# A change to a kernel

A Trainium2 kernel in raw Bass. Each change is traced through the code before it is run; then its result is given, and at the end why.

## The inputs

From the reference program:

~~~python
kernel_name = 'mk_decoder_preln_d1_seqx_r8_2b5367'
~~~

The reference program's inputs, by name, type and shape:

~~~text
x: float32 [16, 64, 512]
ctx_4096: float32 [16, 64, 512]
mask_1x1xSxS2_ff0: float32 [1, 1, 64, 64]
L0_xattn_Wq: float32 [4096, 512]
L0_xattn_Wk: float32 [1024, 512]
L0_xattn_Wv: float32 [1024, 512]
L0_xattn_Wo: float32 [512, 4096]
L0_xattn_q_norm_w: float32 [128]
L0_xattn_k_norm_w: float32 [128]
L0_ffn_gate_w: float32 [16, 512]
L0_ffn_bias: float32 [16]
L0_ffn_Wg: float32 [16, 256, 512]
L0_ffn_Wu: float32 [16, 256, 512]
L0_ffn_Wd: float32 [16, 512, 256]
L0_ffn_Sg: float32 [256, 512]
L0_ffn_Su: float32 [256, 512]
L0_ffn_Sd: float32 [512, 256]
~~~

## The kernel

This version passes the check below. Parts that the changes do not touch are left out, as marked.

~~~python
from contextlib import ExitStack
import concourse.bass as bass
from concourse import mybir
F32 = mybir.dt.float32
F16 = mybir.dt.float16
I32 = mybir.dt.int32
ALU = mybir.AluOpType
ACT = mybir.ActivationFunctionType
AX = mybir.AxisListType
P = 128
B, S, D = 16, 64, 512
T = B * S
NT = T // P
KC = D // P
H, G, HD = 32, 8, 128
HG = H // G
E, I = 16, 256
TOPK = 4
SHARED = E
IC = I // P
SW = 112
TS = 2 * SW
TILES = (T * TOPK + E * (TS - 1)) // TS
NS = 2 * TILES
NTK = NT * TOPK
# ... lines 26 to 29 left out
WS = 64.0
NEG = -1e30
HALF = D // 2
LG = 8
# ... lines 34 to 37 left out
def decoder_kernel(nc, x_half, ctx_t, mask, wq, wkv, wo, qk_norm, gate_t, bias, wgu, wd, h_rows, out):
    with ExitStack() as ctx:
        def sb(name, shape, dt=F32):
            return ctx.enter_context(nc.sbuf_tensor(name, shape, dt))
        def sem(name):
            return ctx.enter_context(nc.semaphore(name))
        ps = ctx.enter_context(nc.psum_tensor("ps", [P, 8, BANK], F32))
        ident = sb("ident", [P, P])
# ... lines 46 to 49 left out
        eps_q = sb("eps_q", [P, 1])
        mask_sb = sb("mask_sb", [P, S])
        norm_sb = sb("norm_sb", [P, 2])
        wqk = sb("wqk", [P, 1])
        gate_st = sb("gate_st", [P, KC, E])
        gate_hi = sb("gate_hi", [P, KC, E], F16)
        gate_lo = sb("gate_lo", [P, KC, E], F16)
# ... lines 57 to 75 left out
        reg_b = sb("reg_b", [P, 4096])
        reg_c = sb("reg_c", [P, 4096])
        xh = reg_x[:, :].rearrange("p (n l) -> p n l", n=B)
        hq = reg_h[:, :].rearrange("p (l n) -> p l n", n=B)
# ... lines 80 to 82 left out
        ctx_st = reg_c[:, :].rearrange("p (k t) -> p k t", k=KC)
# ... lines 84 to 116 left out
        rq = sb("rq", [P, 32])
# ... lines 118 to 122 left out
        wgu_st = [reg[:, 0:2048].rearrange("p (k n) -> p k n", k=KC) for reg in (reg_c, reg_x)]
        wd_st = [reg[:, 2048:3072].rearrange("p (k n) -> p k n", k=IC) for reg in (reg_c, reg_x)]
        wgu_hi, wgu_lo = (wq_hi, wo_hi), (wq_lo, wo_lo)
        wd_hi = [w.rearrange("p (k n) -> p k n", k=IC) for w in (flat(wkv_hi), reg_x[:, 3072:3584].bitcast(F16))]
        wd_lo = [w.rearrange("p (k n) -> p k n", k=IC) for w in (flat(wkv_lo), reg_x[:, 3584:4096].bitcast(F16))]
        z_hi = reg_a[:, 0:1024].bitcast(F16).rearrange("p (c t) -> p c t", c=IC)
        z_lo = reg_a[:, 1024:2048].bitcast(F16).rearrange("p (c t) -> p c t", c=IC)
# ... lines 130 to 136 stand in the diff
            return [region[:, col + i * words:col + (i + 1) * words].bitcast(dt) if dt != F32 else
                    region[:, col + i * words:col + (i + 1) * words] for i in range(2)]
        tz_hi = [w.rearrange("p (c s) -> p c s", c=IC) for w in pair(reg_b, 0, IC * TS, F16)]
        tz_lo = [w.rearrange("p (c s) -> p c s", c=IC) for w in pair(reg_b, IC * TS, IC * TS, F16)]
        tsilu, tz32 = (w.rearrange("p (c s) -> p c s", c=IC) for w in pair(reg_b, 2 * IC * TS, IC * TS))
# ... lines 142 to 148 left out
        sel = sb("sel", [P, NT, E], F16)
        wsum = sb("wsum", [P, NT])
        cw = sb("cw", [P, NT, E])
# ... lines 152 to 157 stand in the diff
        tok_no = sb("tok_no", [P, NT])
        dump_no = sb("dump_no", [P, NS])
        before = sb("before", [P, E, E])
        offs = sb("offs", [P, NT + 1, E])
# ... lines 162 to 174 left out
        need, is_eid, slot, slot_hi, slot_lo, slot_rest, slot_a, slot_b, dump, row_f = carve(
# ... lines 176 to 185 left out
        ctx_in, mask_in, small_in = sem("ctx_in"), sem("mask_in"), sem("small_in")
        wq_in, wkv_in, wo_in = sem("wq_in"), sem("wkv_in"), sem("wo_in")
        wgu_in = [sem(f"wgu_in{i}") for i in range(2)]
        wd_in = [sem(f"wd_in{i}") for i in range(2)]
        zeroed, consts, dve_consts = sem("zeroed"), sem("consts"), sem("dve_consts")
        chain = sem("chain")
        ctx_hi_done, ctx_split = sem("ctx_hi_done"), sem("ctx_split")
        stats1, swapped, var_ready, lnvar_ready, rstd_ready = (
            sem("stats1"), sem("swapped"), sem("var_ready"), sem("lnvar_ready"), sem("rstd_ready"))
        h1_done, x_plus_h = sem("h1_done"), sem("x_plus_h")
        qT1_ps, qT1_done = sem("qT1_ps"), sem("qT1_done")
        gram, s1_shift, e1_done, p1_done = sem("gram"), sem("s1_shift"), sem("e1_done"), sem("p1_done")
        diag_zero, diag_done, h2_done = sem("diag_zero"), sem("diag_done"), sem("h2_done")
        msg, x1_done, x1_moved = sem("msg"), sem("x1_done"), sem("x1_moved")
        h_done, hT_ps, hT_hi_done, hT_split = sem("h_done"), sem("hT_ps"), sem("hT_hi_done"), sem("hT_split")
        wq_hi_done, wq_split = sem("wq_hi_done"), sem("wq_split")
        wkv_hi_done, wkv_split = sem("wkv_hi_done"), sem("wkv_split")
        wo_hi_done, wo_split = sem("wo_hi_done"), sem("wo_split")
        s_ps, q_ps, k_ps, v_ps = sem("s_ps"), sem("q_ps"), sem("k_ps"), sem("v_ps")
        ssq_q_ps, ssq_k_ps, pT_ps, pv_ps, o_ps = (
            sem("ssq_q_ps"), sem("ssq_k_ps"), sem("pT_ps"), sem("pv_ps"), sem("o_ps"))
        q_hi_done, sq32_done, sq_hi_done, sq_split, q_split = (
            sem("q_hi_done"), sem("sq32_done"), sem("sq_hi_done"), sem("sq_split"), sem("q_split"))
        scaled, masked, max_done, shifted, exp_done = (
            sem("scaled"), sem("masked"), sem("max_done"), sem("shifted"), sem("exp_done"))
# ... lines 211 to 217 left out
        ln_q, rq_done, ln_k, rk_done, o_added = (
            sem("ln_q"), sem("rq_done"), sem("ln_k"), sem("rk_done"), sem("o_added"))
        gate_hi_done, gate_split, logits, sig_exp, cw_done = (
            sem("gate_hi_done"), sem("gate_split"), sem("logits"), sem("sig_exp"), sem("cw_done"))
        wgu_hi_done, wgu_split, wd_hi_done, wd_split = (
# ... lines 223 to 226 left out
        numbers, tables, h_stored, cw_stored = sem("numbers"), sem("tables"), sem("h_stored"), sem("cw_stored")
# ... lines 228 to 231 left out
        tT_ps, tT_hi_done, tT_split, cw_slot_done = sem("tT_ps"), sem("tT_hi_done"), sem("tT_split"), sem("cw_slot_done")
        tgu_ps, tsilu_done, tz32_done, tz_hi_done, tz_split = (
            sem("tgu_ps"), sem("tsilu_done"), sem("tz32_done"), sem("tz_hi_done"), sem("tz_split"))
        cw_cmp_done = sem("cw_cmp_done")
        td_ps, y_done = sem("td_ps"), sem("y_done")
        def loaded(r, par):
            return r * 8 + (8 if par else 16)
# ... lines 239 to 250 stand in the diff
        def _(sp):
# ... lines 252 to 257 stand in the diff
            x_pairs = xh.rearrange("p (t b) l -> p t b l", b=2)
            sp.wait_ge(x1_done, 8)
            for half in range(2):
                for b in range(2):
                    sp.dma_start(x_res[b * S:(b + 1) * S, :, half * HALF:(half + 1) * HALF],
                                 x_pairs[half * S:(half + 1) * S, :, b, :]).then_inc(x1_moved, 16)
            with sp.Fori(1, G) as g:
                sp.wait_ge(wq_split, g * KC)
                sp.dma_start(wq_st[:, :, :], wq[g]).then_inc(wq_in, 16)
# ... lines 267 to 278 left out
            def load_expert(n, par):
                e = sp.value_load(eid_int[0:1, bass.ds(n, 1)], min_val=0, max_val=E - 1)
                return (wgu[bass.ds(e, 1), :, :, :].rearrange("o p k n -> p (o k) n"),
                        wd[bass.ds(e, 1), :, :, :].rearrange("o p k n -> p (o k) n"))
            sp.wait_ge(eid_done, 1)
            for r in (1, 2):
                gu_src, d_src = load_expert(r - 1, r % 2)
                if r == 2:
                    sp.wait_ge(wgu_split, KC * (r - 1))
                sp.dma_start(wgu_st[r % 2], gu_src).then_inc(wgu_in[r % 2], 16)
                if r == 2:
                    sp.wait_ge(wd_split, IC * (r - 1))
                sp.dma_start(wd_st[r % 2], d_src).then_inc(wd_in[r % 2], 16)
            for t in range(NT):
                sp.wait_ge(d_added, t + 1)
# ... lines 294 to 307 stand in the diff
            pool.memset(ident[:, :], 0.0).then_inc(zeroed, 1)
            pool.memset(swap[:, :], 0.0).then_inc(zeroed, 1)
# ... lines 310 to 312 left out
            pool.memset(eps_q[:, :], 4096.0 * HD * EPS).then_inc(consts, 1)
# ... lines 314 to 410 left out
            def gather(r, par, copies):
                pool.tensor_copy(from_now[0:SW, par, :], from_row[0:SW, bass.ds((r - 1) * 2, 2)]).then_inc(now, 1)
                pool.wait_ge(now, copies)
                pool.nop(nofuse=True)
                for h in range(2):
                    pool.indirect_dma_start(h_slot[par][0:SW, h, :], None, h_rows, bass.IndirectOffsetOnAxis(
                        ap=from_now[0:SW, par, h:h + 1], axis=0)).then_inc(gathered[par], 16)
            def scatter(r, par, n, copies):
# ... lines 419 to 422 left out
                pool.tensor_copy(to_now[0:SW, par, :], to_row[0:SW, bass.ds((r - 1) * 2, 2)]).then_inc(now, 1)
# ... lines 424 to 426 left out
                pool.nop(nofuse=True)
                for h in range(2):
# ... lines 429 to 440 stand in the diff
                    scatter(r - 2, par, n - 2, ahead + r - 2)
                for c in range(IC):
                    pool.wait_ge(tz_hi_done, 2 * (r - 1) + c + 1)
                    pool.tensor_tensor(tz_lo[par][:, c, :], tz32[:, c, :], tz_hi[par][:, c, :],
# ... lines 445 to 451 stand in the diff
                scatter(r, r % 2, r, TILES + r)
# ... lines 453 to 459 stand in the diff
            act.dma_start(gate_st[:, :, :], gate_t.rearrange("p (k e) -> p k e", k=KC)).then_inc(small_in, 16)
            act.dma_start(bias_sb[:, :], bias).then_inc(small_in, 16)
            def ln_rstd(count, n):
                act.wait_ge(var_ready, count)
                act.activation(lnvar[:, n], lnvar[:, n], ACT.Ln, bias=eps_ln[:, :]).then_inc(lnvar_ready, 1)
# ... lines 465 to 487 stand in the diff
            def first_qT(t):
                act.wait_ge(qT1_ps, t + 1)
                act.activation(qT1[:, 4 * t:4 * t + 4, :], ps[:, 4 + t % 4, :].rearrange("p (j c) -> p j c", c=P),
                               ACT.Copy).then_inc(qT1_done, 1)
            def first_diag(b):
                act.wait_ge(p1_done, b + 1)
                act.wait_ge(diag_zero, 4)
                for k in range(4):
# ... lines 496 to 511 stand in the diff
                               ACT.Copy).then_inc(hT_hi_done, 1)
            def q_parts(p, u):
# ... lines 514 to 516 left out
                act.activation(q_hi[:, j // 2, 8 * th:8 * th + 8, j % 2, :],
                               bank.rearrange("p (b s) -> p b s", s=S), ACT.Copy).then_inc(q_hi_done, 1)
# ... lines 519 to 528 left out
            def probs_hi(i, t):
                act.wait_ge(pT_ps, ev(i, NT, t))
                act.activation(pT_hi[:, t, :], ps[:, 6 + t % 2, 0:256], ACT.Copy).then_inc(pT_hi_done, 1)
            def heads_hi(i, t):
                act.wait_ge(pv_ps, ev(i, NT, t))
                act.activation(o_hi[:, :, t, :, :].rearrange("p h b s -> p b h s"),
                               ps[:, 0:2, 0:256].rearrange("p b (h s) -> p b h s", s=S),
                               ACT.Copy).then_inc(o_hi_done, 1)
# ... lines 537 to 542 left out
            def k_scale(p, th):
                act.wait_ge(ssq_k_ps, ev(p, 2, th))
                act.activation(rk[:, th, :], ps[:, 4 + th, :], ACT.Ln, scale=1.0 / (16 * HD),
                               bias=eps_ln[:, :]).then_inc(ln_k, 1)
                act.wait_ge(ln_k, ev(p, 2, th))
                act.activation(rk[:, th, :], rk[:, th, :], ACT.Exp, scale=-0.5).then_inc(rk_done, 1)
            def k_hi_part(p, th):
                act.wait_ge(k_norm, ev(p, 2, th))
# ... lines 551 to 557 stand in the diff
                act.wait_ge(v_ps, ev(p, 2, th))
                act.activation(v_hi[:, 4 * th:4 * th + 4, :], ps[:, bank, :].rearrange("p (t d) -> p t d", d=HD),
                               ACT.Copy).then_inc(v_hi_done, 1)
            def expert_weights_hi(r, par, c):
                if c == 0:
                    act.wait_ge(wgu_in[par], loaded(r, par))
                act.activation(wgu_hi[par][:, c, :], wgu_st[par][:, c, :], ACT.Copy, scale=WS).then_inc(wgu_hi_done, 1)
# ... lines 565 to 568 left out
            def iteration(i, att, proj, split):
                p = i + 1
                for k in range(8):
# ... lines 572 to 575 left out
                    if att and (4 <= k if proj else k < 4):
                        if k % 4 == 0:
                            act.wait_ge(wo_in, 16 * i + 16)
                            if not proj:
# ... lines 580 to 597 stand in the diff
                    if split and t < KC:
                        if t == 0:
                            act.wait_ge(wq_in, 16 * (i + 3))
                        wq_chunk(t)
                    if att and proj and t in (3, 4):
# ... lines 603 to 615 left out
                if split:
                    act.wait_ge(wkv_in, 16 * (i + 3))
                    wkv_chunk(0)
                    wkv_chunk(1)
            def third_norm(t):
# ... lines 621 to 632 stand in the diff
            iteration(-1, False, True, True)
            with act.Fori(0, G - 2) as i:
                iteration(i, True, True, True)
            iteration(G - 2, True, True, False)
# ... lines 637 to 641 left out
            act.activation(score[:, :, :], ps[:, 7, 0:NT * E].rearrange("p (t e) -> p t e", e=E), ACT.Exp,
                           scale=-1.0 / WS).then_inc(sig_exp, 1)
# ... lines 644 to 667 left out
            def weighted(r, par, n, h):
# ... lines 669 to 673 left out
                act.activation(y[par][0:SW, h, :], ps[0:SW, 6 + h, :], ACT.Copy,
                               scale=cw_slot[0:SW, par, h:h + 1]).then_inc(y_done, 1)
            def step(r, par, n):
                more = n < TILES
# ... lines 678 to 705 left out
        def _(dve):
            steps = [0]
            def then(ins):
# ... lines 709 to 719 stand in the diff
                for n in range(B):
                    last = dve.bn_aggr(mv[:, n, :], bnst[:, n, :])
# ... lines 722 to 740 left out
            for n in range(B):
                dve.tensor_scalar(hq[:, :, n], xh[:, n, :], mean[:, n:n + 1], rstd[:, n:n + 1],
                                  ALU.subtract, ALU.mult).then_inc(h1_done, 1)
            def wq_lo_chunk(c):
                dve.scalar_tensor_tensor(wq_lo[:, c, :], wq_st[:, c, :], WS, wq_hi[:, c, :],
                                         ALU.mult, ALU.subtract).then_inc(wq_split, 1)
# ... lines 747 to 763 stand in the diff
                then(dve.tensor_tensor(blocks, ps[:, b, :].rearrange("p (j m) -> p j m", m=32),
                                       blockmask[:, :].unsqueeze(1).to_broadcast([P, 16, 32]), ALU.add))
                then(dve.tensor_reduce(smx[:, b, :], blocks, AX.X, ALU.max))
                dve.tensor_tensor(blocks, blocks, smx[:, b, :].unsqueeze(2).to_broadcast([P, 16, 32]),
                                  ALU.subtract).then_inc(s1_shift, 1)
            def first_probs(b):
                blocks = e1[:, b, :].rearrange("p (j m) -> p j m", m=32)
                dve.wait_ge(e1_done, b + 1)
                then(dve.tensor_reduce(ssum[:, b, :], blocks, AX.X, ALU.add))
# ... lines 773 to 783 stand in the diff
                dve.wait_ge(msg, u + 1)
                part = xl[:, 32 * u:32 * u + 32, :]
                last = dve.tensor_tensor(part, part, ps[:, (u + 4) % 8, :].rearrange("p (l n) -> p l n", n=B),
                                         ALU.add).then_inc(x1_done, 1)
            dve.wait_ge(x1_done, 8)
# ... lines 789 to 792 left out
            def transposed_lo(base, t, bank):
                dve.wait_ge(hT_hi_done, base + t + 1)
                dve.tensor_tensor(hT_lo[:, :, t * P:(t + 1) * P], ps[:, bank, :].rearrange("p (k c) -> p k c", c=P),
                                  hT_hi[:, :, t * P:(t + 1) * P], ALU.subtract).then_inc(hT_split, 1)
            def v_lo_part(p, th, bank):
# ... lines 798 to 814 stand in the diff
                dve.wait_ge(sq32_done, ev(p, 8, u))
                dve.tensor_tensor(q_lo[:, j // 2, 8 * th:8 * th + 8, j % 2, :],
                                  ps[:, 4 + u % 2, :].rearrange("p (b s) -> p b s", s=S),
                                  q_hi[:, j // 2, 8 * th:8 * th + 8, j % 2, :], ALU.subtract).then_inc(q_split, 1)
            def scale_scores(i, b):
                dve.wait_ge(s_ps, ev(i, 4, b))
                if b == 0:
                    dve.wait_ge(rq_done, i + 1)
                dve.tensor_tensor(prob[:, b, :].rearrange("p (g k) -> p g k", k=S),
                                  ps[:, b, :].rearrange("p (g k) -> p g k", k=S),
                                  rq[:, 8 * b:8 * b + 8].unsqueeze(2).to_broadcast([P, 8, S]),
                                  ALU.mult).then_inc(scaled, 1)
            def row_max(i, b):
                dve.wait_ge(masked, ev(i, 4, b))
                dve.tensor_reduce(rowmax[:, b, :], prob[:, b, :].rearrange("p (g k) -> p g k", k=S),
                                  AX.X, ALU.max).then_inc(max_done, 1)
            def normalise(i, b):
                t = prob[:, b, :].rearrange("p (g k) -> p g k", k=S)
                dve.wait_ge(exp_done, ev(i, 4, b))
                dve.tensor_reduce(rowsum[:, b, :], t, AX.X, ALU.add).then_inc(sum_done, 1)
                dve.wait_ge(sum_done, ev(i, 4, b))
                dve.reciprocal(rowinv[:, b, :], rowsum[:, b, :]).then_inc(inv_done, 1)
                dve.wait_ge(inv_done, ev(i, 4, b))
                dve.tensor_tensor(t, t, rowinv[:, b, :].unsqueeze(2).to_broadcast([P, 8, S]),
                                  ALU.mult).then_inc(prob_done, 1)
            def probs_lo(i, t):
                dve.wait_ge(pT_hi_done, ev(i, NT, t))
                dve.tensor_tensor(pT_lo[:, t, :], ps[:, 6 + t % 2, 0:256], pT_hi[:, t, :],
                                  ALU.subtract).then_inc(pT_split, 1)
            def heads_lo(i, t):
                dve.wait_ge(o_hi_done, ev(i, NT, t))
                dve.tensor_tensor(o_lo[:, :, t, :, :].rearrange("p h b s -> p b h s"),
                                  ps[:, 0:2, 0:256].rearrange("p b (h s) -> p b h s", s=S),
                                  o_hi[:, :, t, :, :].rearrange("p h b s -> p b h s"),
                                  ALU.subtract).then_inc(o_split, 1)
# ... lines 850 to 877 left out
            def third_norm(t):
                dve.wait_ge(rstd_ready, 3 + t)
                dve.tensor_scalar(h_tok[:, t, :], x_res[:, t, :], mv[:, t, 0:1], rstd[:, t:t + 1],
                                  ALU.subtract, ALU.mult).then_inc(h_done, 1)
            def wo_lo_chunk(i, c):
                dve.wait_ge(wo_hi_done, ev(i, HG, c))
                dve.scalar_tensor_tensor(wo_lo[:, c, :], wo_st[:, c, :], WS, wo_hi[:, c, :],
                                         ALU.mult, ALU.subtract).then_inc(wo_split, 1)
            def iteration(i, att, proj, split):
                p = i + 1
# ... lines 888 to 908 stand in the diff
                for t in range(NT if att or split else 0):
                    if att and t >= 1:
                        add_output(i, t - 1)
                        if not proj:
# ... lines 913 to 918 stand in the diff
                        dve.wait_ge(wq_hi_done, ev(i + 2, KC, t - 2))
                        wq_lo_chunk(t - 2)
                    if att and proj and t in (5, 6):
# ... lines 922 to 1015 left out
            then(dve.scalar_tensor_tensor(slot_rest[:, :], slot_hi[:, :], -float(HI8 * SW), slot[:, :],
                                          ALU.mult, ALU.add))
            then(dve.tensor_tensor(lo_cmp, slot_rest[:, :].unsqueeze(2).to_broadcast([P, NTK, HI8 - 1]),
                                   lo_steps[:, :].unsqueeze(1).to_broadcast([P, NTK, HI8 - 1]), ALU.is_ge))
            then(dve.tensor_reduce(slot_lo[:, :], lo_cmp, AX.X, ALU.add))
# ... lines 1021 to 1034 stand in the diff
                dve.scalar_tensor_tensor(x_res[:, t, :], ps[:, t % 4, :], 1.0 / WS, x_res[:, t, :],
                                         ALU.mult, ALU.add).then_inc(d_added, 1)
# ... lines 1037 to 1051 left out
            def slots_lo(r, par):
                for j in range(2):
                    dve.wait_ge(tT_hi_done, 2 * (r - 1) + j + 1)
                    dve.tensor_tensor(tT_lo[par][:, 2 * j:2 * j + 2, :],
                                      ps[:, 4 + j, 0:2 * TS].rearrange("p (k s) -> p k s", k=2),
                                      tT_hi[par][:, 2 * j:2 * j + 2, :], ALU.subtract).then_inc(tT_split, 1)
            def gated_up(r, n, c):
                dve.wait_ge(tsilu_done, 2 * (r - 1) + c + 1)
                if n >= 2:
                    dve.wait_ge(tz_split, 2 * (r - 2) + c + 1)
                dve.scalar_tensor_tensor(tz32[:, c, :], ps[:, c, 256:256 + TS], 1.0 / WS, tsilu[:, c, :],
                                         ALU.mult, ALU.mult).then_inc(tz32_done, 1)
            def slot_weights(r, par, n):
                if n >= 3:
                    dve.wait_ge(y_done, 2 * (r - 2))
                dve.wait_ge(gathered[par], slots_read(r, par))
                dve.tensor_tensor(cw_cmp[0:SW, par, :, :], h_slot[par][0:SW, :, D:HROW],
                                  is_eid[0:SW, bass.ds(r - 1, 1), :].to_broadcast([SW, 2, E]),
                                  ALU.mult).then_inc(cw_cmp_done, 1)
                dve.wait_ge(cw_cmp_done, r)
                dve.tensor_reduce(cw_slot[0:SW, par, :], cw_cmp[0:SW, par, :, :], AX.X, ALU.add).then_inc(cw_slot_done, 1)
            def step(r, par, n):
# ... lines 1074 to 1079 stand in the diff
                if more:
                    expert_weights_lo(r + 1, 1 - par, 2)
                    expert_weights_lo(r + 1, 1 - par, 3)
# ... lines 1083 to 1090 stand in the diff
        @block.tensor
        def _(pe):
            def product(dst, terms, chunks):
                n = len(terms) * len(chunks)
# ... lines 1095 to 1103 left out
            pe.wait_ge(stats1, 1)
            pe.matmul(ps[:, 7, 0:2 * B], swap[:, :], mv[:, :, :].rearrange("p n s -> p (n s)"),
# ... lines 1106 to 1111 stand in the diff
                    for j in range(16):
                        for k in range(4):
                            l0 = LG * (16 * jh + j) + 2 * k
                            q2 = hq[rows, l0:l0 + 2, :].rearrange("p l n -> p (l n)")
# ... lines 1116 to 1129 stand in the diff
                if jh == 1:
                    pe.wait_ge(s1_shift, 4)
# ... lines 1132 to 1138 left out
            def transpose_rows(t):
                pe.wait_ge(h2_done, 2 * t + 2)
                if t >= 4:
                    pe.wait_ge(hT_split, t - 3)
                cols = ps[:, t % 4, :].rearrange("p (h k b c) -> p k b h c", h=2, k=2, b=2)
                for b in range(2):
                    for k in range(2):
                        last = pe.transpose(cols[:, k, b, :, :], h2[:, 2 * t + b, k * P:(k + 1) * P], ident[:, :])
                last.then_inc(hT_ps, 1)
# ... lines 1148 to 1154 left out
            def scores(i, b):
# ... lines 1156 to 1158 left out
                for t in range(2):
                    for m in range(2):
                        for r in range(2):
                            n = 2 * (2 * b + t) + r
                            col = ((t * 2 + m) * 2 + r) * S
# ... lines 1164 to 1190 left out
            def project_v(p, th, bank):
                for t in range(4 * th, 4 * th + 4):
                    rows = slice(t * P, (t + 1) * P)
                    last = product(ps[:, bank, (t % 4) * HD:(t % 4 + 1) * HD],
                                   parts(lambda c: ctx_hi[:, c, rows], lambda c: ctx_lo[:, c, rows],
                                         lambda c: wkv_hi[:, c, HD:2 * HD], lambda c: wkv_lo[:, c, HD:2 * HD]),
                                   range(KC))
                last.then_inc(v_ps, 1)
            def sum_q_squares(p):
                pe.wait_ge(sq_split, 8 * p + 8)
                for t in range(NT):
                    for m in range(2):
# ... lines 1203 to 1209 stand in the diff
            def sum_k_squares(p, th):
                pe.wait_ge(ksq_split, ev(p, 2, th))
                pe.matmul(ps[:, 4 + th, :], ones[:, :], ksq_hi[:, th, :], start=True, stop=False)
                pe.matmul(ps[:, 4 + th, :], ones[:, :], ksq_lo[:, th, :], start=False, stop=True).then_inc(ssq_k_ps, 1)
            def transpose_probs(i, t):
# ... lines 1215 to 1219 left out
                for m in range(2):
                    col = ((t % 2) * 2 + m) * P
# ... lines 1222 to 1235 left out
            def output(i, t):
# ... lines 1237 to 1241 left out
                product(ps[:, 2 + t % 2, :],
# ... lines 1243 to 1245 left out
                        range(HG)).then_inc(o_ps, 1)
            def iteration(i, att, proj, first=False):
                p = i + 1
                if att:
                    for b in range(4):
                        if not first and b >= 2:
                            pe.wait_ge(o_added, i * NT + (b - 3))
                        scores(i, b)
                if proj:
                    for u in range(8):
                        if u < 2:
                            if att:
# ... lines 1258 to 1261 left out
                        project_q(p, u)
                    if att:
# ... lines 1264 to 1274 stand in the diff
                        sum_k_squares(p, 0)
                        sum_k_squares(p, 1)
                    heads_out(i, 0)
                    for t in range(NT):
# ... lines 1279 to 1282 left out
                        if proj and t >= 6:
                            pe.wait_ge(ln_k, ev(p, 2, t - 6))
# ... lines 1285 to 1305 stand in the diff
            with pe.Fori(1, G - 1) as i:
                iteration(i, True, True)
            iteration(G - 1, True, False)
            transpose_tokens(NT - 3, 4 + (NT - 3) % 2)
            transpose_tokens(NT - 2, 4 + (NT - 2) % 2)
            def shared_unit(u):
                if u == 0:
                    pe.wait_ge(wgu_split, KC)
# ... lines 1314 to 1400 left out
            def step(r, par, n):
                if n < TILES:
                    transpose_slots(r + 1, 1 - par, n + 1)
                if n == 1:
                    pe.wait_ge(d_added, NT)
                gate_up(r, par, n)
                if n >= 2:
                    down(r - 1, 1 - par, n - 1)
# ... lines 1409 to 1447 left out
~~~

## The check

Each version is built for the chip and then run in the instruction-level simulator with its race detector on. The run must end, and the outputs must be finite and agree with the reference within bounds. A version can fail by a data race, a semaphore race, a deadlock, NaN or inf, wrong values, a read of memory that it has not written, or a refusal by the build. The simulator fills memory that was never written with NaN and refuses most reads of bytes that still belong to an earlier tile.

## Change 1, to the kernel above

~~~diff
--- before.py
+++ after.py
@@ -130,7 +130,6 @@
         silu = reg_a[:, 2048:3072].rearrange("p (u n) -> p u n", u=2)
         z32 = reg_a[:, 3072:4096].rearrange("p (u n) -> p u n", u=2)
         on_b = reg_b[:, 0:NTK * SW // 2].bitcast(F16).rearrange("p (c s) -> p c s", s=SW)
-        on_a = reg_b[:, 2048:2048 + NTK * NS // 2].bitcast(F16).rearrange("p (c s) -> p c s", s=NS)
         on_tok = flat(wq_st)[:, 0:NTK * NS // 2].bitcast(F16).rearrange("p (c s) -> p c s", s=NS)
         def pair(region, col, n, dt=F32):
             words = n if dt == F32 else n // 2
@@ -152,6 +151,7 @@
         below = sb("below", [P, P], F16)
         row_no = sb("row_no", [P, 1])
         count_up = sb("count_up", [P, P])
+        count16 = sb("count16", [P, P], F16)
         tile_steps = sb("tile_steps", [P, NJT])
         hi_steps = sb("hi_steps", [P, HI8])
         lo_steps = sb("lo_steps", [P, HI8 - 1])
@@ -239,12 +239,13 @@
         def slots_read(r, par):
             return r * 16 + (16 if par else 0)
         def rounds(eng, step):
-            for r in range(1, 5):
+            first, last = 4, 4 + (TILES - 3 - 4) // 2 * 2
+            for r in range(1, first + 1):
                 step(r, r % 2, r)
-            with eng.Fori(2, TILES // 2 - 1) as m:
-                step(2 * m + 1, 1, 5)
-                step(2 * m + 2, 0, 6)
-            for r in (TILES - 1, TILES):
+            with eng.Fori(first // 2, last // 2) as m:
+                step(2 * m + 1, 1, first + 1)
+                step(2 * m + 2, 0, first + 2)
+            for r in range(last + 1, TILES + 1):
                 step(r, r % 2, r)
         block = ctx.enter_context(nc.Block())
         @block.sync
@@ -252,6 +253,7 @@
             xh_d = x_half.rearrange("p (n l) -> p n l", n=B)
             for j in range(4):
                 sp.dma_start(xh[:, 4 * j:4 * j + 4, :], xh_d[:, 4 * j:4 * j + 4, :]).then_inc(x_in[j], 16)
+            sp.dma_start(ctx_st, ctx_t.rearrange("p (k t) -> p k t", k=KC)).then_inc(ctx_in, 16)
             sp.dma_start(wq_st[:, :, :], wq[0]).then_inc(wq_in, 16)
             sp.dma_start(wkv_st[:, :, :], wkv[0]).then_inc(wkv_in, 16)
             sp.dma_start(wo_st[:, :, :], wo[0]).then_inc(wo_in, 16)
@@ -294,14 +296,17 @@
                 sp.dma_start(out[t * P:(t + 1) * P, :], x_res[:, t, :]).then_inc(stored, 16)
             for i in range(2):
                 sp.dma_start(out[T + i * SW:T + (i + 1) * SW, :], x_res[0:SW, i, :]).then_inc(stored, 16)
+            def load_round(r, par):
+                gu_src, d_src = load_expert(r - 1, par)
+                sp.wait_ge(wgu_split, (r - 1) * KC)
+                sp.dma_start(wgu_st[par], gu_src).then_inc(wgu_in[par], 16)
+                sp.wait_ge(wd_split, (r - 1) * IC)
+                sp.dma_start(wd_st[par], d_src).then_inc(wd_in[par], 16)
             with sp.Fori(1, TILES // 2) as m:
-                for par in (1, 0):
-                    r = 2 * m + (1 if par else 2)
-                    gu_src, d_src = load_expert(r - 1, par)
-                    sp.wait_ge(wgu_split, (r - 1) * KC)
-                    sp.dma_start(wgu_st[par], gu_src).then_inc(wgu_in[par], 16)
-                    sp.wait_ge(wd_split, (r - 1) * IC)
-                    sp.dma_start(wd_st[par], d_src).then_inc(wd_in[par], 16)
+                load_round(2 * m + 1, 1)
+                load_round(2 * m + 2, 0)
+            if TILES % 2:
+                load_round(TILES, 1)
             sp.wait_ge(scattered, 2 * 16 * TILES)
         @block.gpsimd
         def _(pool):
@@ -429,12 +434,12 @@
                     pool.indirect_dma_start(out, bass.IndirectOffsetOnAxis(ap=to_now[0:SW, par, h:h + 1], axis=0),
                                             y[par][0:SW, h, :], None, compute_op=ALU.add).then_inc(scattered, 16)
             def step(r, par, n):
-                ahead = r + 2
-                if n <= TILES - 2:
-                    pool.wait_ge(tT_ps, 2 * r)
-                    pool.wait_ge(cw_cmp_done, r)
+                ahead = r + 3
+                if n <= TILES - 3:
+                    pool.wait_ge(tT_ps, 2 * r + 2)
+                    pool.wait_ge(cw_cmp_done, r + 1)
                     pool.nop(nofuse=True)
-                    gather(ahead, par, ahead + (r - 3 if n >= 3 else 0))
+                    gather(ahead, 1 - par, ahead + (r - 3 if n >= 3 else 0))
                 else:
                     ahead = TILES
                 if n >= 3:
@@ -445,7 +450,10 @@
                                        ALU.subtract).then_inc(tz_split, 1)
             pool.wait_ge(rows_done, 1)
             pool.wait_ge(h_stored, 32)
-            for r in (1, 2):
+            for r in (1, 2, 3):
+                if r == 3:
+                    pool.wait_ge(tT_ps, 2)
+                    pool.wait_ge(cw_cmp_done, 1)
                 gather(r, r % 2, r)
             rounds(pool, step)
             for r in (TILES - 1, TILES):
@@ -453,7 +461,6 @@
         @block.scalar
         def _(act):
             act.preload_act_table_set("natural_log_exp_and_others")
-            act.dma_start(ctx_st, ctx_t.rearrange("p (k t) -> p k t", k=KC)).then_inc(ctx_in, 16)
             act.dma_start(mask_sb[0:S, :], mask).then_inc(mask_in, 16)
             act.dma_start(mask_sb[S:P, :], mask).then_inc(mask_in, 16)
             act.dma_start(norm_sb[:, :], qk_norm).then_inc(small_in, 16)
@@ -465,23 +472,15 @@
                 act.wait_ge(lnvar_ready, count)
                 act.activation(rstd[:, n], lnvar[:, n], ACT.Exp, scale=-0.5).then_inc(rstd_ready, 1)
             act.wait_ge(consts, 14)
+            ln_rstd(1, slice(0, B))
             act.wait_ge(ctx_in, 16)
             for c in range(KC):
                 act.activation(ctx_hi[:, c, :], ctx_st[:, c, :], ACT.Copy).then_inc(ctx_hi_done, 1)
-            ln_rstd(1, slice(0, B))
             def wq_chunk(c, first=False):
                 act.activation(wq_hi[:, c, :], wq_st[:, c, :], ACT.Copy, scale=WS).then_inc(wq_hi_done, 1)
             def wkv_chunk(c):
                 act.activation(wkv_hi[:, 2 * c:2 * c + 2, :], wkv_st[:, 2 * c:2 * c + 2, :], ACT.Copy,
                                scale=WS).then_inc(wkv_hi_done, 1)
-            act.wait_ge(wq_in, 16)
-            for c in range(KC):
-                wq_chunk(c)
-            act.wait_ge(wkv_in, 16)
-            for c in range(2):
-                wkv_chunk(c)
-            act.wait_ge(small_in, 48)
-            act.activation(gate_hi[:, :, :], gate_st[:, :, :], ACT.Copy, scale=WS).then_inc(gate_hi_done, 1)
             def first_exp(b):
                 act.wait_ge(s1_shift, b + 1)
                 act.activation(e1[:, b, :], e1[:, b, :], ACT.Exp, scale=float(S) ** -0.5).then_inc(e1_done, 1)
@@ -496,16 +495,21 @@
                     rows = slice(32 * k, 32 * k + 32)
                     act.activation(p1_diag[b][rows, :, rows], p1T[rows, b, :].rearrange("p (j m) -> p j m", m=32),
                                    ACT.Copy).then_inc(diag_done, 1)
-            for b in range(3):
+            for t in range(8):
+                first_qT(t)
+            first_exp(0)
+            for b in range(1, 4):
                 first_exp(b)
-            for t in range(4):
-                first_qT(t)
-            first_exp(3)
-            first_diag(0)
-            for t in range(4, 8):
-                first_qT(t)
-            for b in range(1, 4):
-                first_diag(b)
+                first_diag(b - 1)
+            act.wait_ge(wq_in, 16)
+            for c in range(KC):
+                wq_chunk(c)
+            act.wait_ge(wkv_in, 16)
+            for c in range(2):
+                wkv_chunk(c)
+            act.wait_ge(small_in, 48)
+            act.activation(gate_hi[:, :, :], gate_st[:, :, :], ACT.Copy, scale=WS).then_inc(gate_hi_done, 1)
+            first_diag(3)
             def transposed_hi(base, t, bank):
                 act.wait_ge(hT_ps, base + t + 1)
                 act.activation(hT_hi[:, :, t * P:(t + 1) * P], ps[:, bank, :].rearrange("p (k c) -> p k c", c=P),
@@ -551,7 +555,7 @@
                 act.activation(k_hi[:, th * BANK:(th + 1) * BANK], k32[:, th, :], ACT.Copy).then_inc(k_hi_done, 1)
             def q_rms(p):
                 act.wait_ge(ssq_q_ps, p + 1)
-                act.activation(rq[:, :], ps[:, 6, 0:32], ACT.Ln, scale=WS * WS / 16, bias=eps_q[:, :]).then_inc(ln_q, 1)
+                act.activation(rq[:, :], ps[:, 3, 0:32], ACT.Ln, scale=WS * WS / 16, bias=eps_q[:, :]).then_inc(ln_q, 1)
                 act.wait_ge(ln_q, p + 1)
                 act.activation(rq[:, :], rq[:, :], ACT.Exp, scale=-0.5).then_inc(rq_done, 1)
             def v_hi_part(p, th, bank):
@@ -580,18 +584,22 @@
                                 act.wait_ge(s_ps, ev(i, 4, 3))
                         act.activation(wo_hi[:, k % 4, :], wo_st[:, k % 4, :], ACT.Copy,
                                        scale=WS).then_inc(wo_hi_done, 1)
+                    if att and not proj and k == 2:
+                        probs_hi(i, 0)
+                        probs_hi(i, 1)
+                    if att and not proj and k == 4:
+                        heads_hi(i, 0)
                 if att and proj:
                     k_parts(p, 0)
                     k_parts(p, 1)
                 if proj:
                     q_rms(p)
-                if att:
+                if att and proj:
                     probs_hi(i, 0)
                     probs_hi(i, 1)
-                    if proj:
-                        k_scale(p, 0)
-                        k_scale(p, 1)
                     heads_hi(i, 0)
+                    k_scale(p, 0)
+                    k_scale(p, 1)
                 for t in range(NT if att or split else 0):
                     if att and t + 2 < NT:
                         probs_hi(i, t + 2)
@@ -621,12 +629,16 @@
                 ln_rstd(3 + t, slice(t, t + 1))
             k_parts(0, 0)
             k_parts(0, 1)
+            ln_rstd(2, slice(0, B))
             v_hi_part(0, 0, 6)
+            for t in range(2):
+                transposed_hi(0, t, t % 4)
             v_hi_part(0, 1, 7)
-            ln_rstd(2, slice(0, B))
             k_scale(0, 0)
+            for t in range(2, 5):
+                transposed_hi(0, t, t % 4)
             k_scale(0, 1)
-            for t in range(NT):
+            for t in range(5, NT):
                 transposed_hi(0, t, t % 4)
             k_hi_part(0, 0)
             k_hi_part(0, 1)
@@ -709,11 +721,6 @@
                 steps[0] += 1
                 ins.then_inc(chain, 1)
                 dve.wait_ge(chain, steps[0])
-            dve.wait_ge(numbers, 7)
-            dve.tensor_scalar(below[:, :], count_up[:, :], row_no[:, 0:1], None, ALU.is_gt)
-            dve.tensor_tensor(before[:, :, :], count_up[:, 0:E].unsqueeze(1).to_broadcast([P, E, E]),
-                              count_up[:, 0:E].unsqueeze(2).to_broadcast([P, E, E]), ALU.is_lt)
-            then(dve.memset(offs[:, 0, :], 0.0))
             def half_rows(n):
                 return dve.bn_stats(bnst[:, n, :], xh[:, n, :])
             def joined():
@@ -747,17 +754,6 @@
             def wkv_lo_chunk(c):
                 dve.scalar_tensor_tensor(wkv_lo[:, 2 * c:2 * c + 2, :], wkv_st[:, 2 * c:2 * c + 2, :], WS,
                                          wkv_hi[:, 2 * c:2 * c + 2, :], ALU.mult, ALU.subtract).then_inc(wkv_split, 1)
-            for c in range(KC):
-                dve.wait_ge(wq_hi_done, c + 1)
-                wq_lo_chunk(c)
-            for c in range(2):
-                dve.wait_ge(wkv_hi_done, c + 1)
-                wkv_lo_chunk(c)
-            dve.wait_ge(gate_hi_done, 1)
-            dve.scalar_tensor_tensor(gate_lo[:, :, :], gate_st[:, :, :], WS, gate_hi[:, :, :],
-                                     ALU.mult, ALU.subtract).then_inc(gate_split, 1)
-            dve.wait_ge(small_in, 48)
-            dve.tensor_tensor(wqk[:, :], norm_sb[:, 0:1], norm_sb[:, 1:2], ALU.mult).then_inc(dve_consts, 1)
             def first_shift(b):
                 dve.wait_ge(gram, b + 1)
                 blocks = e1[:, b, :].rearrange("p (j m) -> p j m", m=32)
@@ -773,11 +769,28 @@
                 then(dve.reciprocal(sinv[:, b, :], ssum[:, b, :]))
                 then(dve.tensor_tensor(blocks, blocks, sinv[:, b, :].unsqueeze(2).to_broadcast([P, 16, 32]), ALU.mult))
                 dve.transpose(p1T[:, b, :], e1[:, b, :]).then_inc(p1_done, 1)
+            dve.wait_ge(numbers, 7)
+            dve.tensor_copy(count16[:, :], count_up[:, :])
+            dve.tensor_scalar(below[:, :], count_up[:, :], row_no[:, 0:1], None, ALU.is_gt)
+            dve.tensor_tensor(before[:, :, :], count_up[:, 0:E].unsqueeze(1).to_broadcast([P, E, E]),
+                              count_up[:, 0:E].unsqueeze(2).to_broadcast([P, E, E]), ALU.is_lt)
+            then(dve.memset(offs[:, 0, :], 0.0))
             first_shift(0)
             for b in range(1, 4):
                 first_shift(b)
                 first_probs(b - 1)
             first_probs(3)
+            for c in range(KC):
+                dve.wait_ge(wq_hi_done, c + 1)
+                wq_lo_chunk(c)
+            for c in range(2):
+                dve.wait_ge(wkv_hi_done, c + 1)
+                wkv_lo_chunk(c)
+            dve.wait_ge(gate_hi_done, 1)
+            dve.scalar_tensor_tensor(gate_lo[:, :, :], gate_st[:, :, :], WS, gate_hi[:, :, :],
+                                     ALU.mult, ALU.subtract).then_inc(gate_split, 1)
+            dve.wait_ge(small_in, 48)
+            dve.tensor_tensor(wqk[:, :], norm_sb[:, 0:1], norm_sb[:, 1:2], ALU.mult).then_inc(dve_consts, 1)
             dve.wait_ge(x_plus_h, 4)
             xl = xh.rearrange("p n l -> p l n")
             for u in range(8):
@@ -798,17 +811,15 @@
                 dve.wait_ge(v_hi_done, ev(p, 2, th))
                 dve.tensor_tensor(v_lo[:, 4 * th:4 * th + 4, :], ps[:, bank, :].rearrange("p (t d) -> p t d", d=HD),
                                   v_hi[:, 4 * th:4 * th + 4, :], ALU.subtract).then_inc(v_split, 1)
-            v_lo_part(0, 0, 6)
-            v_lo_part(0, 1, 7)
             row_scales(2, 0)
             dve.wait_ge(rstd_ready, 2)
             for n in range(B):
                 dve.tensor_scalar(h2[:, n, :], xh[:, n, :], mean[:, n:n + 1], rstd[:, n:n + 1],
                                   ALU.subtract, ALU.mult).then_inc(h2_done, 1)
-                if n % 2 == 1 and n >= 5:
-                    transposed_lo(0, n // 2 - 2, (n // 2 - 2) % 4)
-            for t in range(NT - 2, NT):
+            for t in range(NT):
                 transposed_lo(0, t, t % 4)
+            v_lo_part(0, 0, 6)
+            v_lo_part(0, 1, 7)
             def q_lo_part(p, u):
                 j, th = u // 2, u % 2
                 dve.wait_ge(q_hi_done, ev(p, 8, u))
@@ -888,21 +899,34 @@
                 if att and proj:
                     for b in range(4):
                         scale_scores(i, b)
-                for k in range(8):
-                    if att and proj and k < 2:
+                for k in range(8 if proj else 0):
+                    if att and k < 2:
                         row_max(i, 2 * k)
                         row_max(i, 2 * k + 1)
-                    if att and not proj and k < 4:
-                        scale_scores(i, k)
-                    if att and not proj and 1 <= k < 5:
-                        row_max(i, k - 1)
-                    if proj:
-                        q_lo_part(p, k)
+                    q_lo_part(p, k)
                     if att and 2 <= k < 6:
                         normalise(i, k - 2)
                     if att and k >= 4:
                         wo_lo_chunk(i, k - 4)
-                if att:
+                if not proj:
+                    scale_scores(i, 0)
+                    scale_scores(i, 1)
+                    row_max(i, 0)
+                    scale_scores(i, 2)
+                    row_max(i, 1)
+                    wo_lo_chunk(i, 0)
+                    normalise(i, 0)
+                    scale_scores(i, 3)
+                    row_max(i, 2)
+                    probs_lo(i, 0)
+                    probs_lo(i, 1)
+                    normalise(i, 1)
+                    for c in range(1, HG):
+                        wo_lo_chunk(i, c)
+                    row_max(i, 3)
+                    heads_lo(i, 0)
+                    normalise(i, 2)
+                elif att:
                     probs_lo(i, 0)
                     probs_lo(i, 1)
                     heads_lo(i, 0)
@@ -913,6 +937,8 @@
                             third_stats(t - 1)
                     if att and t + 2 < NT:
                         probs_lo(i, t + 2)
+                    if not proj and t == 0:
+                        normalise(i, 3)
                     if att and proj and t in (1, 2):
                         key_norm(p, t - 1)
                     if split and 2 <= t < 2 + KC:
@@ -1021,14 +1047,11 @@
             dve.scalar_tensor_tensor(slot_a[:, :], slot_hi[:, :], float(HI8), slot_lo[:, :], ALU.mult, ALU.add)
             then(dve.scalar_tensor_tensor(slot_b[:, :], slot_lo[:, :], -float(SW), slot_rest[:, :], ALU.mult, ALU.add))
             shared_z(2)
-            dve.tensor_tensor(on_a, slot_a[:, :].unsqueeze(2).to_broadcast([P, NTK, NS]),
-                              count_up[:, 0:NS].unsqueeze(1).to_broadcast([P, NTK, NS]), ALU.is_equal)
-            then(dve.tensor_tensor(on_b, slot_b[:, :].unsqueeze(2).to_broadcast([P, NTK, SW]),
-                                   count_up[:, 0:SW].unsqueeze(1).to_broadcast([P, NTK, SW]), ALU.is_equal))
             shared_z(3)
-            for t in range(NT):
-                ks = slice(t * TOPK, (t + 1) * TOPK)
-                last = dve.tensor_scalar(on_tok[:, ks, :], on_a[:, ks, :], tok_no[:, t:t + 1], None, ALU.mult)
+            for c in range(NTK):
+                dve.tensor_scalar(on_tok[:, c, :], count16[:, 0:NS], slot_a[:, c:c + 1], tok_no[:, c // TOPK:c // TOPK + 1],
+                                  ALU.is_equal, ALU.mult)
+                last = dve.tensor_scalar(on_b[:, c, :], count16[:, 0:SW], slot_b[:, c:c + 1], None, ALU.is_equal)
             last.then_inc(onehots, 1)
             def shared_add(t):
                 dve.wait_ge(d_ps, t + 1)
@@ -1074,6 +1097,7 @@
                 more = n < TILES
                 if more:
                     slots_lo(r + 1, 1 - par)
+                    slot_weights(r + 1, 1 - par, n + 1)
                     expert_weights_lo(r + 1, 1 - par, 0)
                     expert_weights_lo(r + 1, 1 - par, 1)
                 gated_up(r, n, 0)
@@ -1083,8 +1107,6 @@
                 gated_up(r, n, 1)
                 for c in range(IC):
                     down_weights_lo(r, par, c)
-                if more:
-                    slot_weights(r + 1, 1 - par, n + 1)
             slots_lo(1, 1)
             slot_weights(1, 1, 1)
             rounds(dve, step)
@@ -1106,6 +1128,14 @@
                       start=True, stop=True).then_inc(swapped, 1)
             pe.wait_ge(h1_done, B)
             pe.wait_ge(var_ready, 1)
+            for t in range(8):
+                if t >= 4:
+                    pe.wait_ge(qT1_done, t - 3)
+                for j in range(4):
+                    l0 = LG * (4 * t + j)
+                    last = pe.transpose(ps[:, 4 + t % 4, j * P:(j + 1) * P],
+                                        hq[:, l0:l0 + LG, :].rearrange("p l n -> p (l n)"), ident[:, :])
+                last.then_inc(qT1_ps, 1)
             for jh in range(2):
                 for half in range(2):
                     rows = slice(half * S, half * S + S)
@@ -1116,14 +1146,6 @@
                             last = pe.matmul(ps[32 * k:32 * k + 32, 2 * jh + half, 32 * j:32 * j + 32], q2, q2,
                                              start=True, stop=True)
                     last.then_inc(gram, 1)
-            for t in range(8):
-                if t >= 4:
-                    pe.wait_ge(qT1_done, t - 3)
-                for j in range(4):
-                    l0 = LG * (4 * t + j)
-                    last = pe.transpose(ps[:, 4 + t % 4, j * P:(j + 1) * P],
-                                        hq[:, l0:l0 + LG, :].rearrange("p l n -> p (l n)"), ident[:, :])
-                last.then_inc(qT1_ps, 1)
             pe.wait_ge(qT1_done, 8)
             for jh in range(2):
                 pe.wait_ge(diag_done, 8 * jh + 8)
@@ -1203,7 +1225,7 @@
                         for r in range(2):
                             col = (t * 2 + m) * 2 + r
                             for n, part in enumerate((sq_hi, sq_lo)):
-                                last = pe.matmul(ps[:, 6, col:col + 1],
+                                last = pe.matmul(ps[:, 3, col:col + 1],
                                                  part[:, m, 2 * t + r, :, :].rearrange("p h s -> p (h s)"),
                                                  ones[:, 0:1], start=(n == 0), stop=(n == 1))
                 last.then_inc(ssq_q_ps, 1)
@@ -1264,11 +1286,11 @@
                         for th in range(2):
                             pe.wait_ge(q_split, ev(p, 8, 6 + th))
                             project_k(p, th)
+                        pe.wait_ge(scaled, 4 * i + 4)
                     else:
                         pe.wait_ge(v_split, 2)
                     sum_q_squares(p)
                 if att:
-                    pe.wait_ge(ln_q, G if not proj else p + 1)
                     transpose_probs(i, 0)
                     transpose_probs(i, 1)
                     if proj:
@@ -1285,21 +1307,24 @@
                             project_v(p, t - 6, t - 2)
                         if not proj and t >= 3:
                             transpose_tokens(t - 3, 4 + (t - 3) % 2)
+                        if proj and t == 1:
+                            pe.wait_ge(ln_q, p + 1)
                         output(i, t)
             pe.wait_ge(ctx_split, KC)
             for th in range(2):
                 pe.wait_ge(x1_done, th + 1)
                 project_k(0, th)
-            for th in range(2):
-                pe.wait_ge(x1_done, th + 3)
-                project_v(0, th, 6 + th)
             pe.wait_ge(stats1, 2)
             pe.matmul(ps[:, 0, 0:2 * B], swap[:, :], mv[:, :, :].rearrange("p n s -> p (n s)"),
                       start=True, stop=True).then_inc(swapped, 1)
+            for th in range(2):
+                project_v(0, th, 6 + th)
+            pe.wait_ge(var_ready, 2)
+            transpose_rows(0)
+            transpose_rows(1)
             sum_k_squares(0, 0)
             sum_k_squares(0, 1)
-            pe.wait_ge(var_ready, 2)
-            for t in range(NT):
+            for t in range(2, NT):
                 transpose_rows(t)
             iteration(-1, False, True)
             iteration(0, True, True, first=True)
~~~

### Trace

1. Hunks in order.
- `on_a` removed; `count16` (F16, 256 B per partition) added.
- `rounds`: loop bounds recomputed. SP: `ctx_st` load moved here from ACT; `load_round` factored out.
- Pool: gathers run three tiles ahead (`h_slot`, `from_now`, `now`, `gathered`).
- ACT start: `ln_rstd(1)` ahead of the ctx split; all `first_qT` first; `wq`/`wkv`/gate splits after the exps.
- `q_rms` and `sum_q_squares`: bank 6 becomes bank 3.
- ACT and DVE last attention iteration reordered; ACT, DVE and PE second-norm phase reordered.
- DVE: constants moved, `on_tok`/`on_b` built per column, `slot_weights` moved up in `step`.
- PE: qT1 transposes before gram; x1_done waits on v dropped; `scaled` wait added; `ln_q` wait moved to output `t == 1`.

2. Rounds. T=1024, TS=224, so TILES=(4096+3568)//224=34. `last` = 4+(27//2)*2 = 30. Static 1..4, loop m=2..15 covers 5..30, static 31..34. Every tile runs once. In the loop n=5 or 6 and r ≤ 30, so the gather reaches at most 33; static r=31 gathers 34; r=32 gathers none. The count is right.

3. Pool `now` counts. Three opening gathers give 3. At step r, gathers number r+3 and scatters so far r-3: `ahead + (r - 3)`. Step 5: 8+2=10. The scatter then expects `ahead + r - 2`, step 5: 11. Late steps use TILES. Consistent.

4. Does the gather of r+3 overwrite tile r+1 early, or confuse a `gathered` wait? Same parity, but `tT_ps >= 2*r + 2` and `cw_cmp_done >= r + 1` put it after both readers of r+1, which had passed their `gathered` waits. The opening r=3 waits 2 and 1. This closes.

5. Could `slot_weights(r+1)` ahead of `gated_up(r)` lock? It waits `y_done >= 2*(r-1)`. PE `down(r-1)` follows `gate_up(r)`, and its inputs come from step r-1. The danger is ACT doing tile r's z before tile r-1's `weighted`; that order stands in lines 678-705, left out. Undecided.

6. SP: `load_round` visits 3..34 with the same waits; TILES is even, so no extra load. `ctx_st` has the same semaphore and amount on the new queue.

7. Opening phase. PE transposes fill banks 4..7 after `var_ready >= 1`, which closes the statistics in bank 7; t=4..7 wait `qT1_done`. Gram fills banks 0..3. ACT drains all eight qT1 first, so PE proceeds. DVE `first_shift(1)` precedes `first_probs(0)`; ACT `first_exp(1)` precedes `first_diag(0)`; no cycle. `first_diag(3)` waits `p1_done` 4, issued before DVE's weight splits. Whether `ln_rstd(1)` ahead of the ctx split meets a DVE wait on ctx depends on lines 722-740, left out.

8. Second norm. `project_v` lost `x1_done th + 3`, but PE now waits `stats1 >= 2` first, and DVE reaches that after `dve.wait_ge(x1_done, 8)`. Bank 0 is guarded from the swap read by `var_ready >= 2`. `transpose_rows(4)` needs `hT_split` 1; ACT handles t=0,1 before `k_scale(0, 0)`, whose sums PE issues after rows 0 and 1. No cycle there.

9. One-hots. `count16` is written by DVE long before, with chain waits between; integers to 127 are exact in F16; scalars are F32 `[P,1]`. `slot_a` and `slot_b` are behind a `then`. `last` is the final DVE write, so `onehots` covers the set. Closed.

10. Bank 3 as the home of the q square sums. Writer: `pe.matmul(ps[:, 3, col:col + 1], ...)`, then `ssq_q_ps`. Reader: ACT `ps[:, 3, 0:32]`, then `ln_q`. Earlier users: scores b=3 (bank b, as `scale_scores` reads `ps[:, b, :]`) and transposed rows.
In iteration i ≥ 0 with proj, `scaled >= 4*i+4` closes the scores read. In iteration -1, `v_split >= 2` follows all `transposed_lo` on DVE, so rows 3 and 7 are read.

11. Later writers of bank 3. Within iteration i, `output(i, 1)` writes bank 2+1=3, after the new `ln_q >= p + 1`. For middle i=3, `scores(4, 3)` comes after that wait (`ln_q` 5) from iteration 3, so the Ln for p=4 is finished. For the last, i=7, iteration 6 waited `ln_q` 8. Steady state closes.

12. First trip: iteration -1 has `att` False, so no output loop body and no `ln_q` wait. It ends with `sum_q_squares(0)` into bank 3. The next PE code is `iteration(0, True, True, first=True)`, whose scores loop skips `o_added` because `not first` is false. `scores(0, 3)` then writes bank 3. What makes PE wait for ACT's Ln over `ps[:, 3, 0:32]`?

13. Candidates. The `ln_q` wait in iteration 0 is at output `t == 1` and asks for 2, after the scores. `scaled >= 4` also comes after all four scores. `sq_split` 8 and `q_split` precede the sum or come from `q_hi`, both before the Ln. K parts for p=0 are made by `k_hi_part(0, ·)`, ahead of `iteration(-1, ...)` on ACT, so a wait on them implies nothing about `q_rms(0)`. DVE's `rq_done` wait sits in `scale_scores`, whose increment PE does not need before score 3. Three lines of `scores` (1156-1158) are left out; its natural inputs, q and k parts, do not cover the Ln. Before the change bank 6 was next written by transposed probabilities, behind the `ln_q` wait; the move dropped that cover on the first trip.

14. Consequence: PE writing and ACT reading the same bank and columns, with no printed order between them. The Trainium skill's PSUM page says TensorE writing a bank × quadrant while ScalarE reads it is a collision the hardware does not arbitrate. Scores 0..2 give ACT time, but time is no ordering for a race detector.

15. Last attention iteration: DVE and ACT now interleave probabilities with weight splits; `probs_hi(i, 0)` after k=2 needs the first exp on ACT earlier, in lines 572-575, left out. It would be met after iteration 0 anyway.

16. Weighing. The gather, `rounds`, one-hot and norm changes close. The moved `slot_weights` and the reordered last iteration rest on unseen ACT order. The bank 3 reuse between iterations -1 and 0 has no printed ordering and is met early, so the forecast is a data race between `q_rms(0)` and `scores(0, 3)`; only an unseen wait in `scores` would close it.

Verdict before the run: it fails with a data race (chance of passing: 30 in 100).

### Result

The version failed with a data race.

~~~text
PsumBankConflict: PSUM bank conflict (core 0): PE WRITE(ps) and the earlier Activation READ(ps) both use PSUM bank 3, partitions 0-31, and nothing orders them: the earlier instruction is Activation instruction #95 and engine PE is only synchronized with Activation instructions through #94.
Prior Instruction I-954 : ACT Activation wait:S[ssq_q_ps]>=1 out=[dt.float32@rq_set:[[32, 128], [1, 32]]] in=[dt.float32@ps_set+1536:[[4096, 128], [1, 32]], dt.float32@eps_q_set:[[1, 128], [1, 1]], 256, 0] func=ActivationFunctionType.Ln  update:S[ln_q]++1
Current Instruction I-3920 :  PE Matmult out=[dt.float32@ps_set+1536:[[4096, 128], [1, 64]]] in=[dt.float16@k_hi_set+768:[[1024, 128], [1, 64]], dt.float16@reg_a_set+1536:[[8192, 128], [1, 128]]] start_tensor_calc=True stop_tensor_calc=False tile_size=(128, 128) tile_position=(0, 0) 
~~~

## Trying a fix

Steps 12 and 13 found it. I-954 is `q_rms(0)`'s Ln, Activation #95; I-3920 is `scores(0, 3)`'s matmul at offset 1536, bank 3; PE is synchronized only through #94. The first trip needs `ln_q` 1 before that score; later trips already have their `output` wait.

~~~diff
--- before.py
+++ after.py
@@ -1271,4 +1271,6 @@
                 if att:
                     for b in range(4):
+                        if first and b == 3:
+                            pe.wait_ge(ln_q, 1)
                         if not first and b >= 2:
                             pe.wait_ge(o_added, i * NT + (b - 3))
~~~

The Ln increments `ln_q` on completion, and its only producer, `sum_q_squares(0)`, precedes the new wait on PE, so the wait orders the read without a cycle. The second `ln_q` increment needs `ssq_q_ps` 2, which PE raises later. Later trips are covered. The remaining risk is a fault hidden behind this one: the moved `slot_weights` or the reordered last attention iteration, both dependent on left-out lines. Chance of passing: 81 in 100.

The patched version deadlocked.

~~~text
DeadlockException: Deadlock detected!
simulate(): machine quiescent with 11 timeline(s) still parked — deadlock:
  Core 0: ACT waits for DVE, DVE waits for ACT.
  The program has branches, so an instruction said to be still to come may never run.
  Core 0: ACT is stuck at I-1450 (Activation, kernel.py:679): tz32_done (Sem226) is 2 and must be >= 3. DVE I-2837 (TensorScalarPtr, kernel.py:1085) would add 1, but comes 6 instructions after I-2827, where DVE is stuck; 17 more instructions would add to it.
  Core 0: DVE is stuck at I-2827 (EventSemaphore, just before kernel.py:1091): y_done (Sem231) is 0 and must be >= 2. ACT I-1461 (Activation, kernel.py:686) would add 1, but comes 7 instructions after I-1450, where ACT is stuck; 19 more instructions would add to it.
[cut]
~~~

### A second try, on top of the first

The first try's bank fault is gone; a fault it hid now shows, the one that step 5 left open. ACT I-1450 needs `tz32_done` 3, which is 2 * (2 - 1) + 0 + 1: `gated_up(2, n, 0)`. DVE stands before it at I-2827, where `slot_weights(3, 1, 3)` needs `y_done` 2 * (3 - 2) = 2. `y_done` is 0, and its next increment, ACT I-1461 in tile 1's `weighted`, comes after I-1450. The change set this off by moving `slot_weights(r + 1, ...)` ahead of `gated_up(r, ...)`. DVE must release tile r's products before waiting for tile r - 1's weighted output. The old place at the end of `step` does that; an earlier place would likely depend on left-out ACT order. Gathers stay three ahead. The message is cut after these two waits.

~~~diff
--- before.py
+++ after.py
@@ -1098,5 +1098,4 @@
                 if more:
                     slots_lo(r + 1, 1 - par)
-                    slot_weights(r + 1, 1 - par, n + 1)
                     expert_weights_lo(r + 1, 1 - par, 0)
                     expert_weights_lo(r + 1, 1 - par, 1)
@@ -1108,4 +1107,6 @@
                 for c in range(IC):
                     down_weights_lo(r, par, c)
+                if more:
+                    slot_weights(r + 1, 1 - par, n + 1)
             slots_lo(1, 1)
             slot_weights(1, 1, 1)
~~~

Both `gated_up` calls now precede the `y_done` wait, so ACT can pass I-1450 and reach `weighted`. The new risk is Pool, which awaits `cw_cmp_done` r + 1 before `tz_lo` of tile r; that comparison needs only tile r - 1's output, whose Pool work belongs to the preceding step, so no printed cycle remains. Left-out ACT waits, or a race between the deeper gathers and `from_now`, could still fail the run. Chance of passing: 82 in 100.

The patched version passed the check.

The run confirms the added `ln_q` wait and the restored place of `slot_weights` together and, with the last iteration's order kept, that it does not lock; no chip ran the patched version. The patch cures the deadlock but gives up the early `slot_weights`. "needs only tile r - 1's output" is false: the comparison also waits `gathered`. Another place: keep the comparison early and move the `y_done` wait to just before `tensor_reduce`, which writes `cw_slot`, after both `gated_up` calls.

## Why change 1 failed

Two rules decide this version. First, two engines in one PSUM bank and quadrant must be ordered; the rule comes from the message, and the PSUM skill page agrees. Before the change the sums lay in bank 6, away from the scores.

A chip is exposed too: the skill page says such a collision raises an error and gives wrong reads, and a score landing early would replace the sums. Whether the timing overlaps there is not run.

Second, where two engines feed each other in program order, an engine must not wait for a later output of the other before it has issued what the other needs to get there. `weighted` reads `cw_slot`, so its overwrite two tiles later needs the `y_done` wait. Before the change that wait stood at the end of DVE's `step`, after both `gated_up(r, ...)` calls had let ACT go on to tile r - 1's `weighted`.

The trace in hindsight. Steps 12 and 13 decided the first run, with the right pair. Step 5 named the danger that the second run met: the `y_done` wait ahead of `gated_up` locks.

Step 2 is false: "m=2..15 covers 5..30". `Fori(first // 2, last // 2)` is Fori(2, 15), m = 2..14; m = 14 gives 29 and 30.

Step 13 is false: "bank 6 was next written by transposed probabilities". The next printed writer was `sum_q_squares(1)` in iteration 0. It came after `pe.wait_ge(q_split, ev(p, 8, 6 + th))`; DVE reaches those parts only after `scale_scores`, which waits `rq_done`.

The first run settles the doubt about the left-out start of `scores`: no wait there covers the Ln. Step 7's doubt, over left-out DVE lines, is settled too: ACT's Ln comes after `ln_rstd(1)` and the ctx split in its program, so the opening did not lock. The patched version keeps the last iteration's order and passed, so step 15 holds.

To carry over. When a scratch result moves to another PSUM bank, find that bank's next writer on the peeled first trip as well as in the loop, and name the wait that puts it after the reader. When a call moves earlier in an engine's program, check that each wait inside it can be met without the work it now precedes.
